# A change to a kernel

A Trainium2 kernel in Tile for eight cores. Each change is traced through the code before it is run; then its result is given, and at the end why.

## The inputs

From the reference program:

~~~python
kernel_name = 'mk_xattn_ffn_d1_seqx_r2_27e98e'
~~~

The reference program's inputs, by name, type and shape, before any split over the cores:

~~~text
x: bfloat16 [1, 4096, 512]
ctx_1024: bfloat16 [1, 3202, 512]
L0_xattn_Wq: bfloat16 [512, 512]
L0_xattn_bq: bfloat16 [512]
L0_xattn_Wk: bfloat16 [512, 512]
L0_xattn_bk: bfloat16 [512]
L0_xattn_Wv: bfloat16 [512, 512]
L0_xattn_bv: bfloat16 [512]
L0_xattn_Wo: bfloat16 [512, 512]
L0_xattn_bo: bfloat16 [512]
L0_ffn_W_experts: bfloat16 [8, 512, 512]
L0_ffn_b_experts: bfloat16 [8, 512]
L0_ffn_W_router: bfloat16 [8, 512]
L0_ffn_b_router: bfloat16 [8]
~~~

## The kernel

This version passes the check below. Lines that stand in the diff are not repeated here, as marked.

~~~python
import numpy as np
import concourse.bass as bass
from concourse import mybir
BF = mybir.dt.bfloat16
F32 = mybir.dt.float32
AF = mybir.ActivationFunctionType
OP = mybir.AluOpType
PSUM = bass.MemoryType.PSUM
D = 512
NK = 4
H = 16
E = 32
HG = 4
S = 3202
SH = 384
REP = S - 8 * SH
NX = REP - 128
NB = 4
SCALE = 1.0 / float(np.sqrt(E))
EPS = 1e-5
# ... lines 21 to 26 stand in the diff
        "L0_ffn_W_experts": (("core_a", "core_b", "hbm"), None, None),
    }
def _consts():
    ident = np.eye(128, dtype=np.float32)
    m2 = np.zeros((128, HG, H), np.float32)
    for p in range(128):
        for g in range(HG):
            m2[p, g, 4 * g + p // 32] = 1.0
    c1 = np.concatenate([ident, m2.reshape(128, 64)], axis=1)
    vm = np.zeros((32, 512), np.float32)
    for r in range(32):
        vm[r, 32 * (r // 2):32 * (r // 2) + 32] = 1.0
# ... lines 39 to 49 stand in the diff
    ctx = ins["ctx_1024"]
# ... lines 51 to 91 stand in the diff
        nc.sync.dma_start(out=xb[:], in_=x[0].rearrange("(t p) d -> p t d", p=128))
        wo_t = cst.tile([128, NK, D], BF, name="wo_t")
        nc.sync.dma_start(out=wo_t[:], in_=ins["L0_xattn_Wo"].rearrange("(k p) o -> p k o", p=128))
        bo_r = cst.tile([1, D], BF, name="bo_r")
        nc.sync.dma_start(out=bo_r[:], in_=ins["L0_xattn_bo"].rearrange("(a o) -> a o", a=1))
        wr = cst.tile([8, D], BF, name="wr")
        nc.sync.dma_start(out=wr[:], in_=ins["L0_ffn_W_router"][:, :])
        br_r = cst.tile([1, NEXP], BF, name="br_r")
        nc.sync.dma_start(out=br_r[:], in_=ins["L0_ffn_b_router"].rearrange("(a o) -> a o", a=1))
        be_t = cst.tile([8, D], BF, name="be_t")
        nc.sync.dma_start(out=be_t[:], in_=ins["L0_ffn_b_experts"][:, :])
        sel = cst.tile([8, 8, 128], BF, name="sel")
# ... lines 104 to 125 stand in the diff
        kbd = big.tile([128, 2, HG, 32], BF, name="kbd")
        vbd = big.tile([32, 2, D], BF, name="vbd")
        pex = big.tile([32, NB, 128], BF, name="pex")
# ... lines 129 to 241 stand in the diff
                quartets = []
                for b in range(NB):
                    for pair in range(2):
                        for gl in range(2):
                            for q in range(6):
                                quartets.append((b, pair, (gl, q)))
                        if pair == 0:
                            quartets.append((b, None, None))
                units = [(m, i) for m in range(len(quartets)) for i in range(4)]
                groups = [units[k:k + GROUP] for k in range(0, len(units), GROUP)]
                acc = {}
                state = {"g": 0}
                miscq = []
                def later(delay, fn):
# ... lines 256 to 265 stand in the diff
                        return 24, c
                    return 4 * pay[1] + c, 2 * pair + pay[0]
                def emit_extra(hh):
                    t = misc([32, 2, 128])
                    for bb in range(2):
                        for g in range(HG):
                            nc.tensor.matmul(t[:, bb, :], lhsT=kbd[:, hh, g, :], rhs=query(slice(0, 128), 2 * hh + bb, g), start=(bb == 0 and g == 0), stop=(g == HG - 1), skip_group_check=True)
                    nc.scalar.activation(pex[:, 2 * hh:2 * hh + 2, :], t[:], AF.Exp, scale=SCALE)
                def emit_scores(us):
                    s = psr.tile([128, GROUP, 512], F32, name="s", bufs=2)
                    for c in range(4):
                        for j, (m, i) in enumerate(us):
                            rows = slice(32 * i, 32 * i + 32)
                            b = quartets[m][0]
                            kt, g = part(m, c)
                            nc.tensor.matmul(s[:, j, c * 128:(c + 1) * 128], lhsT=KT[rows, b // 2, kt * 128:(kt + 1) * 128], rhs=query(rows, b, g), start=True, stop=True)
                    p = pp.tile([128, GROUP, 512], BF, name="p")
                    k = len(us)
                    nc.scalar.activation(p[:, 0:k, :], s[:, 0:k, :], AF.Exp, scale=SCALE)
                    ph = pp.tile([128, GROUP, 256], BF, name="ph", bufs=6)
                    nc.vector.tensor_tensor(ph[:, 0:k, :], p[:, 0:k, 0:256], p[:, 0:k, 256:512], OP.add)
                    for j, u in enumerate(us):
                        where[u] = (p, ph, j)
                where = {}
                def start_pair(b, pair):
                    a = psr.tile([128, 2, 2, 128], F32, name="acc")
                    acc[(b, pair)] = a
                    for gl in range(2):
                        g = 2 * pair + gl
                        nc.tensor.matmul(a[:, 0, gl, :], lhsT=vbd[:, b // 2, g * 128:(g + 1) * 128], rhs=pex[:, b, :], start=(gl == 0), stop=False, skip_group_check=True)
                        nc.tensor.matmul(a[:, 1, gl, :], lhsT=vmask[:, g * 128:(g + 1) * 128], rhs=pex[:, b, :], start=False, stop=False, skip_group_check=True)
                def emit_pv(m, pair):
                    b = quartets[m][0]
                    a = acc[(b, pair)]
                    whole = quartets[m][1] is None
                    for which in range(2 if whole else 1):
                        for c in (range(2 * pair, 2 * pair + 2) if whole else range(4)):
                            kt, g = part(m, c)
                            for i in range(4):
                                p, _, j = where[(m, i)]
                                nc.tensor.matmul(a[32 * i:32 * i + 32, which, g - 2 * pair, :], lhsT=ones32[:] if which else value(kt, b // 2), rhs=p[:, j, c * 128:(c + 1) * 128], start=False, stop=False, skip_group_check=True)
                def emit_sum(m):
                    b, pair, pay = quartets[m]
                    a = acc[(b, pair)]
                    for c in range(2):
                        for i in range(4):
                            _, ph, j = where[(m, i)]
                            nc.tensor.matmul(a[32 * i:32 * i + 32, 1, pay[0], :], lhsT=ones32[:], rhs=ph[:, j, c * 128:(c + 1) * 128], start=False, stop=(pay == (1, 5) and c == 1), skip_group_check=True)
                attnT = {}
                def finish_pair(b, pair):
                    a = acc.pop((b, pair))
                    if pair == 0:
                        attnT[b] = wk.tile([128, HG, 128], BF, name="attnT")
                    ac = wk.tile([128, 2, 2, 128], F32, name="ac", bufs=1)
                    nc.vector.tensor_copy(ac[:], a[:])
                    rc = wk.tile([128, 2, 128], F32, name="rc", bufs=1)
                    nc.vector.reciprocal(rc[:], ac[:, 1, :, :])
                    nc.vector.tensor_tensor(attnT[b][:, 2 * pair:2 * pair + 2, :], ac[:, 0, :, :], rc[:], OP.mult)
                def ffn_stages(b):
                    st = {}
                    def wo(ks, last):
                        def f():
                            if ks[0] == 0:
                                st["o"] = misc([128, D])
# ... lines 330 to 336 stand in the diff
                                layernorm(x1[:], xn[:])
                                st["x1"], st["xn"] = x1, xn
                        return f
                    def tr():
                        t = misc([128, NK, 128], BF)
                        for k in range(NK):
                            nc.tensor.transpose(t[:, k, :], st["xn"][:, k * 128:(k + 1) * 128], ident)
                        x2 = wk.tile([128, NK, 128], BF, name="x2")
                        nc.vector.tensor_copy(x2[:], t[:])
                        st["x2"] = x2
                    def router():
# ... lines 348 to 354 stand in the diff
                        nc.vector.max(m8[:], lg[:])
                        nm = wk.tile([128, 1], F32, name="nm")
                        nc.vector.tensor_scalar(nm[:], m8[:, 0:1], -1.0, None, OP.mult)
                        st["lg"], st["m8"], st["nm"] = lg, m8, nm
                    def gate():
                        ex = wk.tile([128, NEXP], F32, name="ex")
                        sm = wk.tile([128, 1], F32, name="sm")
                        nc.scalar.activation(ex[:], st["lg"][:], AF.Exp, bias=st["nm"][:], accum_out=sm[:])
                        rsm = wk.tile([128, 1], F32, name="rsm")
                        nc.vector.reciprocal(rsm[:], sm[:])
                        wm = wk.tile([128, NEXP], F32, name="wm")
                        nc.vector.scalar_tensor_tensor(wm[:], st["lg"][:], st["m8"][:, 1:2], ex[:], OP.is_ge, OP.mult)
                        wb = wk.tile([128, NEXP], BF, name="wbb")
                        nc.vector.tensor_scalar(wb[:], wm[:], rsm[:], None, OP.mult)
                        st["w"] = wb
                    def wtr():
                        t = misc([8, 128], BF)
                        nc.tensor.transpose(t[:], st["w"][:], ident)
                        wT = wk.tile([8, 128], BF, name="wT")
                        nc.vector.tensor_copy(wT[:], t[:])
                        st["wT"] = wT
                        st["bc"] = wk.tile([128, NEXP, 128], BF, name="bc", bufs=1)
                        st["xs"] = [None] * NEXP
                    def spread(h):
                        def f():
                            t = misc([128, 4, 128])
                            for e in range(4):
                                nc.tensor.matmul(t[:, e, :], lhsT=sel[:, 4 * h + e, :], rhs=st["wT"][:], start=True, stop=True)
                            nc.vector.tensor_copy(st["bc"][:, 4 * h:4 * h + 4, :], t[:])
                            for e in range(4 * h, 4 * h + 4):
                                xs = cst.tile([128, NK, 128], BF, name=f"xs{e}")
                                nc.vector.tensor_tensor(xs[:], st["x2"][:], st["bc"][:, e, :].unsqueeze(1).to_broadcast([128, NK, 128]), OP.mult)
                                st["xs"][e] = xs
                        return f
                    def moe(e, ks):
                        def f():
                            if e == 0 and ks[0] == 0:
                                st["y"] = misc([128, D])
                                nc.tensor.matmul(st["y"][:], lhsT=st["wT"][:], rhs=be_t[:], start=True, stop=False)
                            for k in ks:
                                nc.tensor.matmul(st["y"][:], lhsT=st["xs"][e][:, k, :], rhs=WA[:, e, k, :], start=False, stop=(e == NEXP - 1 and k == NK - 1))
                            if e == NEXP - 1 and ks[-1] == NK - 1:
                                yb = wk.tile([128, D], BF, name="yb")
                                nc.vector.tensor_tensor(yb[:], st["y"][:], st["x1"][:], OP.add)
                                share(YA[b][:], yb[:], 4 + b, repeat="R p f -> S p R f" if b == NB - 1 else "R p f -> S R p f")
                                nc.sync.dma_start(
                                    out=out[0].rearrange("(r t p) d -> t p r d" if b == NB - 1 else "(r t p) d -> t r p d", r=8, p=128)[b],
                                    in_=YA[b][:])
                        return f
                    d = 0 if b == NB - 1 else 1
                    later(2 * d, wo([0, 1], False))
                    later(d, wo([2, 3], True))
                    later(4 * d, tr)
                    later(2 * d, router)
                    later(2 * d, gate)
                    later(2 * d, wtr)
                    later(d, spread(0))
                    later(d, spread(1))
                    for e in range(NEXP):
                        later(d if e else 2 * d, moe(e, [0, 1]))
                        later(d, moe(e, [2, 3]))
                def w_tr(k):
                    def f():
                        t = misc([128, NK, 128], BF)
                        for o in range(4):
                            nc.tensor.transpose(t[:, o, :], wraw[:, o, k * 128:(k + 1) * 128], ident)
                        nc.vector.tensor_copy(wt_own[:, k, :], t[:].rearrange("p o c -> p (o c)"))
                        if k == NK - 1:
                            share(WA[:], wt_own[:], 3, repeat="R p k o -> S p R k o")
                    return f
                def wr_tr():
                    t = misc([128, NK, NEXP], BF)
# ... lines 427 to 439 stand in the diff
                    b, pair, pay = quartets[m]
                    ready = (4 * m + 3) // GROUP
                    if pay == (0, 0):
                        if pair == 0:
                            tail.append((-1 if b else ready + 1, 0, lambda b=b: start_pair(b, 0)))
                        else:
                            tail += sums
                            sums = []
                            tail.append((0, 0, lambda b=b: finish_pair(b, 0)))
                            tail.append((-1, 0, lambda b=b: start_pair(b, 1)))
                            tail.append((0, 4, lambda m=m - 1: emit_pv(m, 1)))
                    tail.append((ready + LAG, 4, lambda m=m, pair=pair: emit_pv(m, pair or 0)))
                    if pair is not None:
                        sums.append((ready + LAG + 1, 2, lambda m=m: emit_sum(m)))
                        if len(sums) > 2:
                            tail.append(sums.pop(0))
                    if pay == (1, 5) and pair == 1:
                        tail += sums
                        sums = []
                        tail.append((0, 0, lambda b=b: (finish_pair(b, 1), ffn_stages(b))))
                state["hold"] = -1
                def drain(n):
                    cost = 0
                    while tail and cost < 8 and n > state["hold"]:
                        ready, c, fn = tail[0]
                        if ready > n:
                            return cost
                        if ready == -1 and not state.get("waited"):
                            state["hold"] = n + 1
                            state["waited"] = True
                            return cost
                        state["waited"] = False
                        tail.pop(0)
                        fn()
                        cost += c
                    return cost
# ... lines 476 to 481 stand in the diff
                            miscq.pop(0)[1]()
                n = len(groups)
                while tail:
                    state["g"] = n
                    drain(n)
                    n += 1
                while miscq:
                    miscq.pop(0)[1]()
~~~

## The check

Each version is built for the chip and then run in the instruction-level simulator with its race detector on. The run must end, and the outputs must be finite and agree with the reference within bounds. A version can fail by a data race, a semaphore race, a deadlock, NaN or inf, wrong values, a read of memory that it has not written, or a refusal by the build. The simulator fills memory that was never written with NaN and refuses most reads of bytes that still belong to an earlier tile. Tile gives a tile its slot at its first write; tiles of one tag take their slots in the order in which the code first writes them, while other ready work may be reordered; a deadlock over slots is found when the kernel is built. The race detector takes semaphore waits and drains, with what follows from them, as order. Queue order serves between TensorE's matmuls and transposes, except in the row-tile case below; on another engine it does not order a compute instruction's write after an earlier compute instruction's read, whatever the distance. It also counts as data races, when nothing orders them, two engines on one PSUM bank and 32-partition quadrant, reads included; two matmuls from different row tiles of one tiling mode into one bank and quadrant; and two Pool instructions in which different Q7 cores both read or both write the same 16 partitions, the cores being counted from each operand's start partition. A wait on an engine's compute instruction covers its earlier compute instructions. Most reads of SBUF or PSUM bytes last written under another tensor's name are refused, padding included.

## Change 1, to the kernel above

~~~diff
--- before.py
+++ after.py
@@ -21,6 +21,7 @@
 NEXP = 8
 GROUP = 3
 LAG = 2
+WARM = 8
 def input_shard_spec():
     return {
         "x": (None, ("core_a", "core_b", "hbm"), None),
@@ -39,11 +40,11 @@
     sel = np.zeros((8, 8, 128), np.float32)
     for e in range(8):
         sel[e, e, :] = 1.0
-    rep = np.zeros((64, 2, 128), np.float32)
+    rep = np.zeros((64, 128), np.float32)
     for p in range(64):
         for i in range(4):
-            rep[p, p // 32, 32 * i + p % 32] = 1.0
-    return c1, vm, sel.reshape(8, 1024), rep.reshape(64, 256)
+            rep[p, 32 * i + p % 32] = 1.0
+    return c1, vm, sel.reshape(8, 1024), rep
 def kernel(tc, ins, outs):
     nc = tc.nc
     x = ins["x"]
@@ -51,41 +52,39 @@
     out = outs[0]
     ET = mybir.EngineType
     c1_np, vm_np, sel_np, rep_np = _consts()
-    pid = nc.sync.partition_id()
     with tc.tile_pool(name="cst", bufs=1) as cst, \
             tc.tile_pool(name="big", bufs=1) as big, \
             tc.tile_pool(name="pp", bufs=8) as pp, \
             tc.tile_pool(name="wk", bufs=2) as wk:
+        xq = big.tile([128, 4, D], BF, name="xq")
+        xv = x[0].rearrange("(r g i) d -> g r (i d)", g=4, i=4)
+        for g in range(4):
+            (nc.sync if g % 2 else nc.scalar).dma_start(out=xq[32 * g:32 * g + 32].rearrange("p i d -> p (i d)"), in_=xv[g])
+        c1f = cst.tile([128, 192], BF, name="c1f")
+        nc.gpsimd.dma_start(out=c1f[:], in_=nc.inline_tensor(c1_np, name="c1tab")[:])
+        ident = c1f[:, 0:128]
+        pid = nc.sync.partition_id()
         xo = big.tile([128, 4, D], BF, name="xo")
         nc.sync.dma_start(out=xo[:, 0:3, :], in_=ctx[0, bass.ds(pid * SH, SH), :].rearrange("(t p) d -> p t d", p=128))
         wk_t = cst.tile([128, NK, D], BF, name="wk_t")
         nc.scalar.dma_start(out=wk_t[:], in_=ins["L0_xattn_Wk"].rearrange("(k p) o -> p k o", p=128))
-        c1f = cst.tile([128, 192], BF, name="c1f")
-        nc.gpsimd.dma_start(out=c1f[:], in_=nc.inline_tensor(c1_np, name="c1tab")[:])
-        ident = c1f[:, 0:128]
-        xq = big.tile([128, 4, D], BF, name="xq")
-        xv = x[0].rearrange("(r g i) d -> i g r d", g=4, i=4)
-        for i in range(4):
-            for g in range(4):
-                nc.sync.dma_start(out=xq[32 * g:32 * g + 32, i, :], in_=xv[i, g])
-        nc.scalar.dma_start(out=xo[:, 3, :], in_=ctx[0, 8 * SH:8 * SH + 128, :])
+        nc.sync.dma_start(out=xo[:, 3, :], in_=ctx[0, 8 * SH:8 * SH + 128, :])
         xe = big.tile([NX, D], BF, name="xe")
-        nc.scalar.dma_start(out=xe[:], in_=ctx[0, 8 * SH + 128:S, :])
+        nc.sync.dma_start(out=xe[:], in_=ctx[0, 8 * SH + 128:S, :])
+        bk_r = cst.tile([1, D], BF, name="bk_r")
+        nc.gpsimd.dma_start(out=bk_r[:], in_=ins["L0_xattn_bk"].rearrange("(a o) -> a o", a=1))
+        bq16 = cst.tile([16, 4, E], BF, name="bq16")
+        nc.gpsimd.dma_start(out=bq16[:], in_=ins["L0_xattn_bq"].rearrange("(h a e) -> h a e", a=1, e=E).to_broadcast([16, 4, E]))
         wq_t = cst.tile([128, NK, D], BF, name="wq_t")
         nc.scalar.dma_start(out=wq_t[:], in_=ins["L0_xattn_Wq"].rearrange("(k p) o -> p k o", p=128))
-        bk4 = cst.tile([4, 128], BF, name="bk4")
-        nc.gpsimd.dma_start(out=bk4[:], in_=ins["L0_xattn_bk"].rearrange("(g p) -> g p", p=128))
-        bq16 = cst.tile([16, 4, E], BF, name="bq16")
-        for i in range(4):
-            nc.gpsimd.dma_start(out=bq16[:, i, :], in_=ins["L0_xattn_bq"].rearrange("(h e) -> h e", e=E))
+        rept = cst.tile([64, 128], BF, name="rept")
+        nc.gpsimd.dma_start(out=rept[:], in_=nc.inline_tensor(rep_np, name="reptab")[:])
         wv_t = cst.tile([128, NK, D], BF, name="wv_t")
-        nc.scalar.dma_start(out=wv_t[:], in_=ins["L0_xattn_Wv"].rearrange("(k p) o -> p k o", p=128))
+        nc.sync.dma_start(out=wv_t[:], in_=ins["L0_xattn_Wv"].rearrange("(k p) o -> p k o", p=128))
         bvb = cst.tile([128, D], BF, name="bvb")
         nc.gpsimd.dma_start(out=bvb[:], in_=ins["L0_xattn_bv"].rearrange("(a o) -> a o", a=1).to_broadcast([128, D]))
         vmask = cst.tile([32, D], BF, name="vmask")
         nc.gpsimd.dma_start(out=vmask[:], in_=nc.inline_tensor(vm_np, name="vmtab")[:])
-        rept = cst.tile([64, 2, 128], BF, name="rept")
-        nc.gpsimd.dma_start(out=rept[:].rearrange("p a b -> p (a b)"), in_=nc.inline_tensor(rep_np, name="reptab")[:])
         wraw = big.tile([128, NK, D], BF, name="wraw")
         nc.sync.dma_start(out=wraw[:], in_=ins["L0_ffn_W_experts"][0].rearrange("(t p) i -> p t i", p=128))
         xb = big.tile([128, NB, D], BF, name="xb")
@@ -104,22 +103,24 @@
         nc.gpsimd.dma_start(out=sel[:].rearrange("e a b -> e (a b)"), in_=nc.inline_tensor(sel_np, name="seltab")[:])
         ones32 = cst.tile([128, 32], BF, name="ones32")
         nc.vector.memset(ones32[:], 1.0)
-        ones_r = cst.tile([1, 128], BF, name="ones_r")
-        nc.vector.memset(ones_r[:], 1.0)
+        ones_w = cst.tile([1, SH], BF, name="ones_w")
+        nc.vector.memset(ones_w[:], 1.0)
+        ones_r = ones_w[:, 0:128]
         neghalf = cst.tile([128, 1], F32, name="neghalf")
         nc.vector.memset(neghalf[:], -0.5)
         zw = cst.tile([128, 512], BF, name="zw")
         nc.vector.memset(zw[:], 0.0)
         KR = big.tile([64, 8, SH + REP], BF, name="KR")
-        VA = big.tile([128, 8, 5, 64], BF, name="VA")
-        QR = big.tile([128, 8, 2, 4, 32], BF, name="QR")
+        VA = [big.tile([128, 8, 5, E], BF, name=f"VA{h}") for h in range(2)]
+        QR = [big.tile([128, 8, 4, 32], BF, name=f"QR{h}") for h in range(2)]
         WA = big.tile([128, 8, NK, D], BF, name="WA")
         YA = [nc.dram_tensor(f"ya{b}", [8, 128, D], BF) for b in range(NB - 1)]
         YA.append(big.tile([128, 8, D], BF, name="YA3"))
         k_own = big.tile([64, 8, SH + REP], BF, name="k_own")
-        v_own = big.tile([128, 5, D], BF, name="v_own")
-        nc.vector.memset(v_own[:, 4, :], 0.0)
-        q_own = big.tile([128, H, 128], BF, name="q_own")
+        v_own = [big.tile([128, 5, 8 * E], BF, name=f"v_own{h}") for h in range(2)]
+        for h in range(2):
+            nc.vector.memset(v_own[h][:, 4, :], 0.0)
+        q_own = [big.tile([128, 8, 128], BF, name=f"q_own{h}") for h in range(2)]
         wt_own = big.tile([128, NK, D], BF, name="wt_own")
         cT = big.tile([128, NK, SH + REP], BF, name="cT")
         KT = big.tile([128, 2, 25 * 128], BF, name="KT")
@@ -129,113 +130,127 @@
         cex = big.tile([128, NK, 32], BF, name="cex")
         xT = big.tile([128, NK, 4, 128], BF, name="xT")
         wrT = cst.tile([128, NK, NEXP], BF, name="wrT")
-        bkf = cst.tile([128, 4], F32, name="bkf")
         bqf = cst.tile([128, H], F32, name="bqf")
         def layernorm(src, dst):
             st = wk.tile([128, 6], F32, name="st")
             nc.vector.bn_stats(st[:], src)
             mv = wk.tile([128, 2], F32, name="mv")
             nc.vector.bn_aggr(mv[:], st[:])
+            rs = wk.tile([128, 1], F32, name="rs")
             ve = wk.tile([128, 1], F32, name="ve")
             nc.vector.tensor_scalar(ve[:], mv[:, 1:2], EPS, None, OP.add)
-            rs = wk.tile([128, 1], F32, name="rs")
             nc.gpsimd.tensor_tensor(rs[:], ve[:], neghalf[:], OP.pow)
             nc.vector.tensor_scalar(dst, src, mv[:, 0:1], rs[:], OP.subtract, OP.mult)
         with tc.collective(
             replica_groups=[list(range(8))],
-            shared_outs=[KR[:], VA[:], QR[:], WA[:]] + [y[:] for y in YA],
-            sems=4 + NB,
+            shared_outs=[KR[:], VA[0][:], VA[1][:], QR[0][:], QR[1][:], WA[:]] + [y[:] for y in YA],
+            sems=7 + NB,
         ) as cc, tc.manual_schedule(engines={ET.PE, ET.Activation}):
             def share(dst, src, sem, **pat):
                 inc = cc.remote_dma_broadcast_einops(dst, src, remote_sem=cc.sems[sem], **pat)
                 cc.wait_inc(cc.sems[sem], inc, acquire=[dst])
-            with tc.tile_pool(name="ps0", bufs=8, space=PSUM) as ps0:
+            def copy(eng, dst, src):
+                if eng == 0:
+                    nc.scalar.activation(dst, src, AF.Copy)
+                else:
+                    nc.vector.tensor_copy(dst, src)
+            def k_matmuls(hh, kp, s, lo, n):
+                for k in range(NK + 1):
+                    for u in range(4):
+                        col = (4 * s + u) * 64 + hh * E
+                        nc.tensor.matmul(
+                            kp[32 * u:32 * u + 32, :],
+                            lhsT=wk_t[:, k, col:col + E] if k < NK else bk_r[:, col:col + E],
+                            rhs=cT[:, k, lo:lo + n] if k < NK else ones_w[:, 0:n], start=(k == 0), stop=(k == NK))
+            def q_heads(hh, c0, n, alloc):
+                qp = alloc([128, n, 128])
+                for c in range(c0, c0 + n):
+                    h = 2 * c + hh
+                    for k in range(NK):
+                        for i in range(4):
+                            nc.tensor.matmul(qp[32 * i:32 * i + 32, c - c0, :], lhsT=wq_t[:, k, h * E:(h + 1) * E], rhs=xT[:, k, i, :], start=(k == 0), stop=(k == NK - 1))
+                bias = bqf[:].rearrange("p (c h) -> p h c", h=2)[:, hh, c0:c0 + n]
+                nc.vector.tensor_tensor(q_own[hh][:, c0:c0 + n, :], qp[:], bias.unsqueeze(2).to_broadcast([128, n, 128]), OP.add)
+            def v_tile(hh, t, alloc):
+                rows = 128 if t < 4 else 32
+                vp = alloc([rows, 8 * E])
+                for k in range(NK):
+                    nc.tensor.matmul(
+                        vp[:].rearrange("p (c e) -> p c e", e=E),
+                        lhsT=cT[:, k, t * 128:(t + 1) * 128] if t < 4 else cex[:, k, :],
+                        rhs=wv_t[:, k, :].rearrange("p (c h e) -> p h c e", h=2, e=E)[:, hh], start=(k == 0), stop=(k == NK - 1))
+                nc.vector.tensor_tensor(
+                    v_own[hh][0:rows, t, :].rearrange("p (c e) -> p c e", e=E), vp[:].rearrange("p (c e) -> p c e", e=E),
+                    bvb[0:rows, :].rearrange("p (c h e) -> p h c e", h=2, e=E)[:, hh], OP.add)
+            def share_k(hh):
+                share(KR[32 * hh:32 * hh + 32], k_own[32 * hh:32 * hh + 32], 4 * hh, rearrange="R p S f -> S p R f")
+            def share_q(hh):
+                share(QR[hh][:].rearrange("p r g q -> p r (g q)"), q_own[hh][:], 4 * hh + 1, rearrange="R p S f -> S p R f")
+            def share_v(hh):
+                share(VA[hh][:], v_own[hh][:], 4 * hh + 2, rearrange="R p t (S f) -> S p R t f")
+            def replicate(hh, r, alloc, eng):
+                n = SH if r < 8 else REP
+                part = slice(32 * hh, 32 * hh + 32)
+                src = KR[part, r, 0:SH] if r < 8 else KR[part, 0, SH:SH + REP]
+                kp = alloc([128, n])
+                nc.tensor.matmul(kp[:], lhsT=rept[part, :], rhs=src, start=True, stop=True)
+                m = min(n, SH) if r < 8 else 128
+                copy(eng, KT[:, hh, r * SH:r * SH + m], kp[:, 0:m])
+                if r == 8:
+                    kex = wk.tile([128, NX], BF, name="kex")
+                    nc.vector.tensor_copy(kex[:], kp[:, 128:REP])
+                    nc.vector.tensor_tensor(
+                        kbd[:, hh].rearrange("p g (h j) -> p g h j", j=NX),
+                        kex[:].unsqueeze(1).unsqueeze(1).to_broadcast([128, HG, H, NX]),
+                        c1f[:, 128:192].rearrange("p (g h) -> p g h", g=HG).unsqueeze(3).to_broadcast([128, HG, H, NX]),
+                        OP.mult)
+            def spread_v(hh):
+                nc.vector.tensor_tensor(
+                    vbd[:, hh].rearrange("p (j d) -> p j d", d=E),
+                    VA[hh][0:32, 0, 4, :].unsqueeze(1).to_broadcast([32, H, E]),
+                    vmask[:].rearrange("p (j d) -> p j d", d=E), OP.mult)
+            with tc.tile_pool(name="ps0", bufs=4, space=PSUM) as ps0:
+                def alloc0(shape, dt=F32):
+                    return ps0.tile(shape, dt, name="ps")
                 scr = wk.tile([128, 1], F32, name="scr")
                 nc.scalar.activation(scr[:], neghalf[:], AF.Exp)
-                wps = ps0.tile([128, 512], F32, name="ps")
-                for i in range(8):
+                wps = alloc0([128, 512])
+                for i in range(WARM):
                     nc.tensor.matmul(wps[:], lhsT=zw[:, 0:128], rhs=zw[:], start=True, stop=True)
-                def transpose_rows(src, rows, col, dst):
-                    tp = ps0.tile([128, NK, 128], BF, name="ps")
+                def transpose_rows(src, rows, dst, eng):
+                    tp = alloc0([128, NK, 128], BF)
                     for k in range(NK):
                         nc.tensor.transpose(tp[:, k, 0:rows], src[:, k * 128:(k + 1) * 128], ident[0:rows, 0:rows])
-                    nc.vector.tensor_copy(dst[:, :, col:col + rows], tp[:, :, 0:rows])
-                for t in range(3):
-                    transpose_rows(xo[:, t, :], 128, t * 128, cT)
-                transpose_rows(xo[:, 3, :], 128, SH, cT)
-                transpose_rows(xe[:], NX, SH + 128, cT)
-                tp = ps0.tile([128, 4], BF, name="ps")
-                nc.tensor.transpose(tp[:], bk4[:], ident[0:4, 0:4])
-                nc.vector.tensor_copy(bkf[:], tp[:])
-                for s in range(4):
-                    for lo, n in ((0, SH), (SH, REP)):
-                        kp = ps0.tile([128, n], F32, name="ps")
-                        for k in range(NK):
-                            for u in range(2):
-                                nc.tensor.matmul(kp[64 * u:64 * u + 64, :], lhsT=wk_t[:, k, (2 * s + u) * 64:(2 * s + u + 1) * 64], rhs=cT[:, k, lo:lo + n], start=(k == 0), stop=(k == NK - 1))
-                        for u in range(2):
-                            rows = slice(64 * u, 64 * u + 64)
-                            if u == 0:
-                                nc.scalar.activation(k_own[:, 2 * s + u, lo:lo + n], kp[rows, :], AF.Identity, bias=bkf[rows, s:s + 1])
-                            else:
-                                nc.vector.tensor_scalar(k_own[:, 2 * s + u, lo:lo + n], kp[rows, :], bkf[rows, s:s + 1], None, OP.add)
-                share(KR[:], k_own[:], 0, rearrange="R p S f -> S p R f")
+                    copy(eng, dst, tp[:, :, 0:rows])
+                for t in range(4):
+                    transpose_rows(xo[:, t, :], 128, cT[:, :, t * 128:(t + 1) * 128], t % 2)
+                transpose_rows(xe[:], NX, cT[:, :, SH + 128:SH + REP], 0)
                 for i in range(4):
-                    xh = wk.tile([128, D], BF, name="xh")
-                    layernorm(xq[:, i, :], xh[:])
-                    tp = ps0.tile([128, NK, 128], BF, name="ps")
-                    for k in range(NK):
-                        nc.tensor.transpose(tp[:, k, :], xh[:, k * 128:(k + 1) * 128], ident)
-                    nc.vector.tensor_copy(xT[:, :, i, :], tp[:])
-                tp = ps0.tile([128, H], F32, name="ps")
+                    layernorm(xq[:, i, :], xq[:, i, :])
+                kpa = ps0.tile([128, 2, 512], F32, name="kpa", bufs=1)
+                kpb = ps0.tile([128, 2, 512], F32, name="kpb", bufs=1)
+                for lo, n, kp in ((0, SH, kpa), (SH, REP, kpb)):
+                    for s in range(2):
+                        k_matmuls(0, kp[:, s, 0:n], s, lo, n)
+                    for u in range(4):
+                        copy(int(u == 3 if n == SH else u > 0), k_own[0:32, :, lo:lo + n].rearrange("p (s u) f -> p u s f", u=4)[:, u], kp[32 * u:32 * u + 32, :, 0:n])
+                share_k(0)
+                tp = alloc0([128, H])
                 nc.tensor.matmul(tp[:], lhsT=bq16[:].rearrange("h i e -> h (i e)"), rhs=ident[0:16, 0:16], start=True, stop=True)
                 nc.vector.tensor_copy(bqf[:], tp[:])
-                for h4 in range(4):
-                    qp = ps0.tile([128, 4, 128], F32, name="ps")
-                    for hh in range(4):
-                        h = 4 * h4 + hh
-                        for k in range(NK):
-                            for i in range(4):
-                                nc.tensor.matmul(qp[32 * i:32 * i + 32, hh, :], lhsT=wq_t[:, k, h * E:(h + 1) * E], rhs=xT[:, k, i, :], start=(k == 0), stop=(k == NK - 1))
-                    nc.vector.tensor_tensor(q_own[:, 4 * h4:4 * h4 + 4, :], qp[:], bqf[:, 4 * h4:4 * h4 + 4].unsqueeze(2).to_broadcast([128, 4, 128]), OP.add)
-                share(QR[:].rearrange("p r h g q -> p r h (g q)"), q_own[:], 1, rearrange="R p (S h) f -> S p R h f")
-                for t in range(4):
-                    vp = ps0.tile([128, D], F32, name="ps")
-                    for k in range(NK):
-                        nc.tensor.matmul(vp[:], lhsT=cT[:, k, t * 128:(t + 1) * 128], rhs=wv_t[:, k, :], start=(k == 0), stop=(k == NK - 1))
-                    nc.vector.tensor_tensor(v_own[:, t, :], vp[:], bvb[:], OP.add)
+                for i in range(4):
+                    transpose_rows(xq[:, i, :], 128, xT[:, :, i, :], i % 2)
+                q_heads(0, 0, 4, alloc0)
+                q_heads(0, 4, 4, alloc0)
+                share_q(0)
                 nc.vector.tensor_copy(
                     cex[:].rearrange("p k (h j) -> p k h j", j=NX),
                     cT[:, :, SH + 128:SH + REP].unsqueeze(2).to_broadcast([128, NK, H, NX]))
-                vp = ps0.tile([32, D], F32, name="ps")
-                for k in range(NK):
-                    nc.tensor.matmul(vp[:], lhsT=cex[:, k, :], rhs=wv_t[:, k, :], start=(k == 0), stop=(k == NK - 1))
-                nc.vector.tensor_tensor(v_own[0:32, 4, :], vp[:], bvb[0:32, :], OP.add)
-                share(VA[:], v_own[:], 2, rearrange="R p t (S f) -> S p R t f")
-                def replicate(hh, r, alloc, eng):
-                    n = SH if r < 8 else REP
-                    src = KR[:, r, 0:SH] if r < 8 else KR[:, 0, SH:SH + REP]
-                    kp = alloc([128, n])
-                    nc.tensor.matmul(kp[:], lhsT=rept[:, hh, :], rhs=src, start=True, stop=True)
-                    m = min(n, SH) if r < 8 else 128
-                    if eng == 0:
-                        nc.scalar.activation(KT[:, hh, r * SH:r * SH + m], kp[:, 0:m], AF.Copy)
-                    else:
-                        nc.vector.tensor_copy(KT[:, hh, r * SH:r * SH + m], kp[:, 0:m])
-                    if r == 8:
-                        kex = wk.tile([128, NX], BF, name="kex")
-                        nc.vector.tensor_copy(kex[:], kp[:, 128:REP])
-                        nc.vector.tensor_tensor(
-                            kbd[:, hh].rearrange("p g (h j) -> p g h j", j=NX),
-                            kex[:].unsqueeze(1).unsqueeze(1).to_broadcast([128, HG, H, NX]),
-                            c1f[:, 128:192].rearrange("p (g h) -> p g h", g=HG).unsqueeze(3).to_broadcast([128, HG, H, NX]),
-                            OP.mult)
-                        nc.vector.tensor_tensor(
-                            vbd[:, hh].rearrange("p (j d) -> p j d", d=E),
-                            VA[0:32, 0, 4, hh * E:(hh + 1) * E].unsqueeze(1).to_broadcast([32, H, E]),
-                            vmask[:].rearrange("p (j d) -> p j d", d=E), OP.mult)
-                for n, r in enumerate([8, 0, 1, 2, 3, 4, 5, 6, 7]):
-                    replicate(0, r, lambda sh: ps0.tile(sh, F32, name="ps"), 1 if r == 8 else n % 2)
+                for t in range(5):
+                    v_tile(0, t, alloc0)
+                share_v(0)
+                for n, r in enumerate([0, 1, 8, 2, 3, 4, 5, 6, 7]):
+                    replicate(0, r, alloc0, n % 2)
             with tc.tile_pool(name="psr", bufs=1, space=PSUM, reuse_waits="tile") as psr:
                 def misc(shape, dt=F32):
                     return psr.tile(shape, dt, name="misc")
@@ -256,10 +271,10 @@
                     base = miscq[-1][0] if miscq else state["g"]
                     miscq.append((max(base, state["g"]) + delay, fn))
                 def query(rows, b, g):
-                    return QR[rows, 4 * (b % 2):4 * (b % 2) + 4, b // 2, g, :]
+                    return QR[b // 2][rows, 4 * (b % 2):4 * (b % 2) + 4, g, :]
                 def value(kt, hh):
                     r, t = (kt // 3, kt % 3) if kt < 24 else (0, 3)
-                    return VA[:, r, t, hh * E:(hh + 1) * E]
+                    return VA[hh][:, r, t, :]
                 def part(m, c):
                     b, pair, pay = quartets[m]
                     if pair is None:
@@ -330,7 +345,7 @@
                             for k in ks:
                                 nc.tensor.matmul(st["o"][:], lhsT=attnT[b][:, k, :], rhs=wo_t[:, k, :], start=(k == 0), stop=False)
                             if last:
-                                nc.tensor.matmul(st["o"][:], lhsT=ones_r[:], rhs=bo_r[:], start=False, stop=True)
+                                nc.tensor.matmul(st["o"][:], lhsT=ones_r, rhs=bo_r[:], start=False, stop=True)
                                 x1 = wk.tile([128, D], F32, name="x1")
                                 nc.vector.tensor_tensor(x1[:], st["o"][:], xb[:, b, :], OP.add)
                                 xn = wk.tile([128, D], BF, name="xn")
@@ -348,7 +363,7 @@
                         t = misc([128, NEXP])
                         for k in range(NK):
                             nc.tensor.matmul(t[:], lhsT=st["x2"][:, k, :], rhs=wrT[:, k, :], start=(k == 0), stop=False)
-                        nc.tensor.matmul(t[:], lhsT=ones_r[:], rhs=br_r[:], start=False, stop=True)
+                        nc.tensor.matmul(t[:], lhsT=ones_r, rhs=br_r[:], start=False, stop=True)
                         lg = wk.tile([128, NEXP], F32, name="lg")
                         nc.vector.tensor_copy(lg[:], t[:])
                         m8 = wk.tile([128, 8], F32, name="m8")
@@ -427,13 +442,35 @@
                     for k in range(NK):
                         nc.tensor.transpose(t[:, k, :], wr[:, k * 128:(k + 1) * 128], ident[0:8, 0:8])
                     nc.vector.tensor_copy(wrT[:], t[:])
-                emit_extra(0)
                 for k in range(NK):
                     later(1, w_tr(k))
                 later(1, wr_tr)
-                for r in range(9):
-                    later(2, lambda r=r: replicate(1, r, misc, 1))
-                later(2, lambda: emit_extra(1))
+                def k_late(s, lo, n):
+                    kp = misc([128, n])
+                    k_matmuls(1, kp[:], s, lo, n)
+                    for u in range(4):
+                        copy(1, k_own[32:64, 4 * s + u, lo:lo + n], kp[32 * u:32 * u + 32, :])
+                    if (s, lo) == (1, SH):
+                        share_k(1)
+                def q_late(c):
+                    q_heads(1, c, 2, misc)
+                    if c == 6:
+                        share_q(1)
+                def v_late(t):
+                    v_tile(1, t, misc)
+                    if t == 4:
+                        share_v(1)
+                for s in range(2):
+                    later(1, lambda s=s: k_late(s, 0, SH))
+                for s in range(2):
+                    later(1, lambda s=s: k_late(s, SH, REP))
+                for c in range(0, 8, 2):
+                    later(1, lambda c=c: q_late(c))
+                for t in range(5):
+                    later(1, lambda t=t: v_late(t))
+                for n, r in enumerate([8, 0, 1, 2, 3, 4, 5, 6, 7]):
+                    later(2 if n == 0 else 1, lambda r=r: replicate(1, r, misc, 1))
+                later(1, lambda: (spread_v(1), emit_extra(1)))
                 tail = []
                 sums = []
                 for m in range(len(quartets)):
@@ -476,6 +513,9 @@
                 for n, us in enumerate(groups):
                     state["g"] = n
                     emit_scores(us)
+                    if n == 0:
+                        spread_v(0)
+                        emit_extra(0)
                     cost = drain(n)
                     for _ in range(2 if cost == 0 else 1 if cost <= 6 else 0):
                         if miscq and miscq[0][0] <= n:
~~~

### Trace

1. Hunks in order.
- 21: `WARM = 8`.
- 39: `rep` becomes [64,128].
- 51: `xq` loads as four DMAs; `c1f` and `pid` move and the `wv_t` load goes to `nc.sync`; `bk_r` replaces `bk4`; `bq16` becomes one broadcast DMA.
- 104: `ones_w` [1,384] with `ones_r` as a view; `VA`, `QR`, `v_own`, `q_own` split in halves.
- 129: `bkf` goes; `shared_outs` grows; `sems=7 + NB`; new helpers send K, Q, V per half on semaphores `4 * hh`, `4 * hh + 1`, `4 * hh + 2`; `ps0` has `bufs=4` plus `kpa` and `kpb`.
- 256: `query` and `value` index the halves.
- 330, 348: `ones_r` without a slice.
- 427: the second half goes into `miscq`.
- 476: `spread_v(0)` and `emit_extra(0)` follow the first scores.

2. Does `xq` keep its row order? The old form put row 16r+4g+i at partition 32g+r, slot i. The new view `"(r g i) d -> g r (i d)"` puts the same row there. The `bq16` broadcast gives [16,4,32] with head h on partition h, as the four copies did. Both agree.

3. `rep`: row p has ones at 32i + p%32. For `part` = 32..63, `rept[part, :]` repeats the 32 rows over four quadrants, and `KR[part, r, 0:SH]` starts on the same partition 32. Both operands share row group 1, so the row position is legal.

4. PSUM in `ps0`: tag `ps` takes 4 banks, and `kpa`, `kpb` are [128,2,512] F32 = 4096 bytes = 2 banks each. Total 4+2+2 = 8 banks, exactly full. Slice `kp[:, s, 0:n]` lies in one bank, with n=384 or REP = 3202-3072 = 130.

5. `k_matmuls(0, ...)`: for s=0,u=0 col=0; s=0,u=3 col=192; s=1,u=3 col=448. Head `hh` of core 4s+u lands in quadrant u. Each quadrant sees `start` at k=0 and adds through k=4. At k=4 `bk_r[:, col:col + E]` is [1,32] and `ones_w[:, 0:n]` is [1,n], both at partition 0; `ones_w` is filled by a memset under its own name. The Trainium skill's PSUM page clears bits per bank and quadrant, so the four interleaved groups do not clear one another. The K=1 product adds the bias in the same quadrant. K=128 and K=1 at row 0 are not two different row tiles of one mode.

6. Evacuation: `"p (s u) f -> p u s f"` at u gives cores u and 4+u, [32,2,n], matching `kp[32u:32u+32, :, 0:n]`. ACT takes u=0..2 and DVE u=3 for n=384; the quadrants differ, so no bank-quadrant conflict. All 514 columns of partitions 0..31 are written before `share_k(0)`. In `k_late` partitions 32..63 are written for s=0,1 and both ranges, and `(s, lo) == (1, SH)` is the last call.

7. Q: `q_heads(0,0,4)` covers c=0..3, h=2c; the bias view `"p (c h) -> p h c"` picks the same heads. `q_late` runs c=0,2,4,6 with n=2 and shares at c=6. `QR[hh]` as [128,8,128] matches one 128-wide head per core. A later c's `start` clears bits only of finished groups in the bank.

8. Layernorm in place on `xq[:, i, :]`: statistics read it, then the last `tensor_scalar` rewrites it element for element with one access pattern; the transposes read it afterwards through Tile's dependencies. The missing `xh` takes nothing else with it.

9. V: `vp` is [rows,256], and the weight and `bvb` views select head hh of each core. t=4 uses `cex`, copied from `cT` before `v_tile`, and writes 32 rows onto the memset slice. `VA[hh]` receives [128,8,5,32]; `value` reads `VA[hh][:, r, t, :]`. Shapes agree.

10. Late order: 400 units make 134 groups; b=2 begins at unit 200, group 66. The late queue holds 5+4+4+5+9+1 = 28 entries with delays summing to about 29. At one or two pops per group most are out by group 40 to 50, before `query` needs `QR[1]`. `emit_extra(0)` comes after `emit_scores` of group 0 and before `drain(0)`, and `start_pair(0, 0)` is ready at group 2. No early read shows.

11. Semaphores. New senders: K0 on 0, Q0 on 1, V0 on 2, K1 on 4, Q1 on 5, V1 on 6; WA stays on 3. Which do the outputs use? The unchanged line reads `share(YA[b][:], yb[:], 4 + b, ...)`. No hunk covers it: the offset is +15 at both line 348 and line 427. So YA0 uses 4, YA1 5, YA2 6, YA3 7. `sems=7 + NB` provides 11, so 8, 9 and 10 are never used, while 4, 5 and 6 each carry two broadcasts. Before the change 4 to 7 belonged to YA alone.

12. Does reuse matter? Take cores A, B, C. B waits on semaphore 4 for the K1 increments of all senders. A, having all K1 pieces itself, can reach batch 0's `moe` end and broadcast YA0, which increments B's semaphore 4. That B has received C's K1 is not implied by A having received it. A's YA0 does follow B's own K1, Q1 and V1 sends, but those come from `k_late`, `q_late`, `v_late`, whose operands are local; no data in them depends on B's K1 wait, whose first reader is `replicate(1, ...)`, queued later. So by data flow a YA0 increment can stand in for C's missing K1 increment in B's wait. The same holds for Q1 with YA1 on 5 and V1 with YA2 on 6.

13. Could an order close it? If `wait_inc` sits on the very queue that sends the next broadcast, B's Q1 send follows B's K1 wait, and A's wait for Q1 would order YA0 after it. The lines of `wait_inc` and its engine are not printed, and the Trainium skill does not say. Nothing printed puts the Q1 send behind the K1 wait: `acquire=[dst]` ties the wait to readers of `dst`.

14. SBUF: `xh`, `bkf`, `bk4` go, half of `rept` goes, `ones_w` adds 512 bytes and the halves sum to the old sizes. Growth is nil.

15. Weighing: the layouts, banks and views of the change close. The fault is the unmoved `4 + b`, which makes K1, Q1, V1 share semaphores with YA0, YA1, YA2, so one wait can be met by different senders' increments. A semaphore race is the forecast; a pass remains possible only if the waits themselves order the later sends.

Verdict before the run: it fails with a semaphore race (chance of passing: 13 in 100).

### Result

The version failed with a semaphore race.

~~~text
concourse.bass_interp.WorkerRaceCondition: Worker process crashed during simulation: 1 (exit code 1), 2 (exit code 1), 3 (exit code 1), 4 (exit code 1), 5 (exit code 1), 6 (exit code 1), 7 (exit code 1), 8 (exit code 1)
Worker 1 raised bass_rust.SemaphoreRace: core 3 (I-3508) increments semaphore 105:collective_4_88 from 18 to 20 and is ordered neither after PE (I-11803)'s wait for it >= 16 nor after core 0 (I-1035) (incremented it to 2), core 6 (I-1035) (incremented it to 4), core 1 (I-1035) (incremented it to 6), core 3 (I-1035) (incremented it to 8), core 7 (I-1035) (incremented it to 10), core 4 (I-1035) (incremented it to 12), core 5 (I-1035) (incremented it to 14), core 2 (I-1035) (incremented it to 16), which that wait counted: on hardware it may land first and be what that wait saw instead.
(The other workers' errors are in this exception's `raised`, and on stderr.)
~~~

## Trying a fix

Steps 11 and 12 found this fault. `collective_4_88` is likely slot 4: the eight I-1035 increments to 16 are likely K1's, the count PE I-11803 waits for, and core 3's I-3508, from 18 to 20, is likely YA0's, sent through the unmoved `4 + b`.

~~~diff
--- before.py
+++ after.py
@@ -412,5 +412,5 @@
                                 yb = wk.tile([128, D], BF, name="yb")
                                 nc.vector.tensor_tensor(yb[:], st["y"][:], st["x1"][:], OP.add)
-                                share(YA[b][:], yb[:], 4 + b, repeat="R p f -> S p R f" if b == NB - 1 else "R p f -> S R p f")
+                                share(YA[b][:], yb[:], 7 + b, repeat="R p f -> S p R f" if b == NB - 1 else "R p f -> S R p f")
                                 nc.sync.dma_start(
                                     out=out[0].rearrange("(r t p) d -> t p r d" if b == NB - 1 else "(r t p) d -> t r p d", r=8, p=128)[b],
~~~

With `7 + b` the four output broadcasts use slots 7 to 10, inside the 11 that `sems=7 + NB` allocates. Slots 0 to 6 carry K0, Q0, V0, WA, K1, Q1 and V1, so each slot has one broadcast and one total of 16. No memory or instruction is added. The remaining risk is a second fault in the split layouts or the late queue that the race hid; the trace found none, so a pass is likely. Chance of passing: 87 in 100.

The patched version passed the check.

The pass confirms the shared slots as the fault: `7 + b` alone ended the run without a race, although the patched version was not run on a chip. It cures the sharing, adds no order and gives up nothing of the change. Reading I-1035 as K1 and I-3508 as YA0 stays a guess, since no printed line numbers the instructions. Q1 with YA1 and V1 with YA2 moved in the same line, so neither pair was tested alone.

## Why change 1 failed

The deciding rule is the detector's, stated in its message: an increment is reported when it is ordered neither after the wait nor after the increments which that wait counted. `cc.wait_inc` supplies neither order, as by default it executes nothing. Before the change K, Q, V and WA held 0 to 3, so 4 to 7 were YA's alone.

A sender's own YA0 follows its `replicate(1, ...)` and `emit_extra(1)` through the first-in, first-out `miscq` and PE's program order. A stand-in would therefore need another core's K1 piece to be still missing here long after that; no printed run shows it. No run on a chip is printed, so no harm there is shown; the message says only that the increment may land first on hardware.

The trace in hindsight. Step 11 decided it, and its counts hold. Step 10's "one or two pops per group" is false: `2 if cost == 0 else 1 if cost <= 6 else 0` also allows none; its 28 entries, delays of 29 and 134 groups recount correctly. Step 14 leaves out `bk_r`, a new row of 1024 bytes; with the 512 of `ones_w` it still stays below the 2048 that the two `xh` buffers free. Step 13 left a doubt on unprinted lines, "If `wait_inc` sits on the very queue"; the settled fact closes it, since `wait_inc` runs nothing by default, and the result agrees. Step 12 gives the right stand-in; its Q1/YA1 and V1/YA2 pairs are not confirmed by the failing run, whose printed message names one semaphore.

To carry over. When a change adds broadcasts and enlarges `sems`, list every `share` slot, including those on lines the diff leaves alone, and check that no two broadcasts with waits of their own use one number unless something orders the later increments after the earlier wait, or after the increments that this wait counts.
